# A change to a kernel

A Trainium2 kernel in raw Bass. Each change is traced through the code before it is run; then its result is given, and at the end why.

## The inputs

The reference program's inputs, by name, type and shape:

~~~text
x: float32 [16, 128, 256]
ctx_2048: float32 [16, 128, 256]
L0_attn_wq: float32 [256, 256]
L0_attn_wk: float32 [256, 256]
L0_attn_wv: float32 [256, 256]
L0_attn_wo: float32 [256, 256]
L0_attn_bern_u: float32 [1, 16]
L0_ffn_router_w: float32 [32, 256]
L0_ffn_e_bias: float32 [32]
L0_ffn_W_gate: float32 [32, 256, 128]
L0_ffn_W_up: float32 [32, 256, 128]
L0_ffn_W_down: float32 [32, 128, 256]
L0_ffn_shared_gate: float32 [256, 256]
L0_ffn_shared_up: float32 [256, 256]
L0_ffn_shared_down: float32 [256, 256]
L1_attn_W_key: float32 [64, 256]
L1_attn_W_value: float32 [64, 256]
L1_attn_W_output: float32 [256, 64]
L1_attn_W_shift: float32 [256, 256]
L1_attn_gate: float32 [256]
L1_attn_time_decay: float32 [64]
L1_attn_time_first: float32 [64]
L1_attn_ln_gamma: float32 [256]
L1_attn_ln_beta: float32 [256]
L1_ffn_router_w: float32 [256, 8]
L1_ffn_gate_up_w: float32 [8, 256, 256]
L1_ffn_down_w: float32 [8, 128, 256]
L1_ffn_shared_gate_w: float32 [256, 128]
L1_ffn_shared_up_w: float32 [256, 128]
L1_ffn_shared_down_w: float32 [128, 256]
~~~

## The kernel

This version passes the check below. Parts that the changes do not touch are left out, as marked.

~~~python
from contextlib import ExitStack
import concourse.bass as bass
from concourse import mybir
F32 = mybir.dt.float32
BF16 = mybir.dt.bfloat16
I32 = mybir.dt.int32
U32 = mybir.dt.uint32
ALU = mybir.AluOpType
ACT = mybir.ActivationFunctionType
AX = mybir.AxisListType
NB, T, D = 16, 128, 256
KT = D // 128
# ... lines 13 to 19 left out
HX = 8
DX = T // HX
TERMS = 6
QPART = (0, 1, 2, 0, 1, 0)
KPART = (0, 0, 0, 1, 1, 2)
NSTACK = TERMS * DX
# ... lines 26 to 52 left out
EX0, TOP0, GROUPS, TOPG = 32, 4, 8, 3
CAP = -(-5 * NB * T // (4 * EX0))
SLOTS = EX0 * CAP
# ... lines 56 to 58 left out
NS = 64
EX1, TOP1, I1 = 8, 2, 128
EXS = EX1 + 1
def await_count(eng, sem, count):
    if isinstance(count, int) and count <= 0:
# ... lines 64 to 67 left out
def live(n, k, total=NB):
    return not isinstance(n, int) or 0 <= n - k < total
def seen(n, k=0):
    return min(n - k, NB - 1) + 1 if isinstance(n, int) else n - k + 1
class Count:
    def __init__(self, sem):
        self.sem, self.base, self.n = sem, 0, 0
    def did(self, ins):
        ins.then_inc(self.sem, 1)
        self.n += 1
    def sync(self, eng):
        await_count(eng, self.sem, self.base + self.n)
def pipeline(eng, step, head, unroll, last_phase, count=None, per_step=0, total=NB,
             past=0, per_turn=None):
# ... lines 82 to 99 left out
        count.base, count.n = base + turns * n0, 0
    for n in range(total, total + last_phase):
        peeled(n)
def decoder_kernel(nc, A, out):
    with ExitStack() as ctx:
        def keep(name, shape, dt=F32):
            return ctx.enter_context(nc.sbuf_tensor(name, shape, dt))
        def sem(name):
            return ctx.enter_context(nc.semaphore(name))
        bank = ctx.enter_context(nc.psum_tensor("bank", [128, 8, 512], F32))
        x_sb = keep("x_sb", [128, NB, D])
        moments = keep("moments", [128, NB, 2])
        mean_var = keep("mean_var", [128, 2, 2])
        zero_eps = keep("zero_eps", [128, 2])
        rstd = keep("rstd", [128, NB])
        minus_half = keep("minus_half", [128, 1])
        bn6 = keep("bn6", [128, 3, 6])
        const = keep("const", [128, CONST_COLS])
        def table(name, rows=128):
# ... lines 119 to 125 stand in the diff
        x_ready = sem("x_ready")
        out_stored = sem("out_stored")
        dve_chain, act_chain = Count(sem("dve_done")), Count(sem("act_done"))
        NBUF = 4
        STACK_DMAS = 6
        PART_DMAS = 6
# ... lines 132 to 138 left out
        k_stack = keep("k_stack", [128, NBUF, HX, D], BF16)
# ... lines 140 to 151 left out
        pad_ready = sem("pad_ready")
# ... lines 153 to 160 left out
        def sb(name, shape, dt=F32):
            return scope.enter_context(nc.sbuf_tensor(name, shape, dt))
        wqk = sb("wqk", [128, KT, 2 * D])
        wv = sb("wv", [128, KT, D])
        wo = sb("wo", [128, KT, D])
        rope_cos, rope_sin = table("rope_cos"), table("rope_sin")
        key_of_head = table("key_of_head")
        spread = table("spread", NK0)
        pick3 = table("pick3", NK0)
# ... lines 170 to 175 stand in the diff
        a_v = sb("a_v", [NK0, 2, D])
        a_rot = sb("a_rot", [128, 2 * D])
        a_cos = sb("a_cos", [128, 2 * D])
        a_qk = sb("a_qk", [128, 2, 2 * D])
        a_qT = sb("a_qT", [128, 2, KT, T])
# ... lines 181 to 187 left out
        a_vp = sb("a_vp", [NK0, H0, 32])
# ... lines 189 to 217 left out
        RING = 8
        wgu = sb("wgu", [128, EXS, KT, 2 * I0])
        wdn = sb("wdn", [128, EXS, D])
        m_wr = sb("m_wr", [128, KT, EX0])
        m_wgu = sb("m_wgu", [128, KT, 2 * SH0])
        m_wdn = sb("m_wdn", [128, KT, D])
# ... lines 224 to 227 left out
        m_bias = sb("m_bias", [128, EX0])
# ... lines 229 to 258 left out
        GB = 4
        g_y = sb("g_y", [128, GB, TOP0, D])
        xp_dram = nc.dram_tensor("xp_dram", (SLOTS, D), F32).ap()
        y_dram = nc.dram_tensor("y_dram", (SLOTS + 1, D), F32).ap()
        m_w_loaded = sem("m_w_loaded")
        ring_in = [sem(f"ring_in{i}") for i in range(RING)]
        slots_zero, y_zero, y_used = sem("slots_zero"), sem("y_zero"), sem("y_used")
# ... lines 266 to 278 left out
        y_in = [sem(f"y_in{i}") for i in range(GB)]
        f_wshift = sb("f_wshift", [128, KT, D])
        f_wkv = sb("f_wkv", [128, 2, KT, 2 * NS])
        f_wo = sb("f_wo", [NS, D])
        f_gate = sb("f_gate", [128, 2, D])
        f_affine = sb("f_affine", [128, 2, KT])
        f_time = sb("f_time", [NS, 4])
# ... lines 286 to 299 left out
        (f_loaded, f_pe, f_h_ready, f_hT_in_psum, f_hT_ready, f_shift_in_psum, f_xs_ready, f_var_ready,
         f_rstd_ready, f_z_ready, f_zT_in_psum, f_zT_ready, f_kv_in_psum, f_k_ready, f_wkvx_ready,
         f_state_ready, f_out_in_psum, f_gate_exp, f_setup) = (sem(x) for x in (
             "f_loaded", "f_pe", "f_h_ready", "f_hT_in_psum", "f_hT_ready", "f_shift_in_psum",
# ... lines 304 to 330 left out
        def stats(dve, count, b, ready=None, way=0):
            hold(dve)
            count.did(nc.vector.bn_stats(bn6[:, way, :], x_sb[:, b, :]))
            count.sync(dve)
            hold(dve)
            count.did(nc.vector.bn_aggr(mean_var[:, way, :], bn6[:, way, :]))
            count.sync(dve)
            nc.vector.tensor_tensor(moments[:, b, :], mean_var[:, way, :], zero_eps[:, :],
                                    ALU.add).then_inc(ready or stats_ready, 1)
        def pool_rstd(pool, b, done, stats_of=None, ready=None):
            await_count(pool, stats_of or stats_ready, done + b + 1)
            nc.gpsimd.tensor_tensor(rstd[:, bass.ds(b, 1)], moments[:, b, 1:2], minus_half[:, 0:1],
                                    ALU.pow).then_inc(ready or rstd_ready, 1)
        s_bank = bank[:, 4:8, 0:4 * NK0].rearrange("p b (h k) -> p b h k", h=4)
        def attn_tensor(pe):
            def step(n, u, uses):
# ... lines 347 to 362 left out
                if live(n, 0):
                    pe.wait_ge(a_h_ready, n + 1)
                    await_count(pe, x_ready, n - 3)
# ... lines 366 to 387 left out
                if live(n, 2):
                    pe.wait_ge(a_e3_ready, n - 1)
                    await_count(pe, x_ready, seen(n, 3))
# ... lines 391 to 406 left out
                if live(n, 2):
# ... lines 408 to 410 left out
                    for g in range(KT):
                        for den in range(2):
                            col = (den * KT + g) * T
                            for odd in range(2):
                                for j in range(4):
                                    h = HG * g + 2 * j + odd
                                    w = half_ones[0:NK0, odd, :] if den else a_vp[:, h, :]
# ... lines 418 to 463 left out
        def attn_vector(dve):
            count = dve_chain
            def step(n, u, uses):
                p0, p1, p2, p3 = u % 2, (u - 1) % 2, u % 2, (u - 1) % 2
                if live(n, 0):
                    dve.wait_ge(rstd_ready, n + 1)
                    await_count(dve, a_hT_in_psum, n - 1)
                    nc.vector.tensor_scalar(a_h[:, p0, :], x_sb[:, n, :], moments[:, n, 0:1],
                                            rstd[:, bass.ds(n, 1)], ALU.subtract, ALU.mult).then_inc(a_h_ready, 1)
                if live(n, 1):
# ... lines 474 to 476 left out
                    for c0, c1, k0 in ((0, SINK, 0), (SINK, NK0, REC0)):
                        w = c1 - c0
                        nc.vector.tensor_tensor(
                            a_kb[:, p1, :, :, c0:c1],
                            kT[:, :, k0:k0 + w].unsqueeze(2).to_broadcast([128, KT, HG, w]),
                            key_of_head.unsqueeze(1).unsqueeze(3).to_broadcast([128, KT, HG, w]),
                            ALU.mult).then_inc(a_kb_ready, 1)
                if live(n, 3):
                    b = n - 3
                    dve.wait_ge(a_out_in_psum, n - 2)
                    nc.vector.tensor_tensor(x_sb[:, b, :], bank[:, 0, 0:D], x_sb[:, b, :],
                                            ALU.add).then_inc(x_ready, 1)
                if live(n, 2):
                    dve.wait_ge(a_pT_ready, 4 * (n - 1))
                    await_count(dve, a_spread_in_psum, n - 2)
                    nc.vector.tensor_tensor(
                        a_e3[:, :, :], a_pT[:, :, T - 1].unsqueeze(1).to_broadcast([NK0, 3, H0]),
                        pick3.unsqueeze(2).to_broadcast([NK0, 3, H0]),
                        ALU.mult).then_inc(a_e3_ready, 1)
                if live(n, 0):
# ... lines 497 to 502 left out
                    for c, s in ((0, half), (half, 0)):
                        count.did(nc.vector.tensor_tensor(
                            rot[:, :, c:c + half], raw[:, :, s:s + half],
                            rope_sin[:, c:c + half].unsqueeze(1).to_broadcast([128, heads, half]),
                            ALU.mult))
                    count.did(nc.vector.tensor_tensor(
                        a_cos[:, :].rearrange("p (h c) -> p h c", h=heads), raw,
                        rope_cos.unsqueeze(1).to_broadcast([128, heads, HD0]), ALU.mult))
                    count.sync(dve)
                    nc.vector.tensor_tensor(a_qk[:, p0, :], a_cos[:, :], a_rot[:, :],
                                            ALU.add).then_inc(a_qk_ready, 1)
                if live(n, 2):
# ... lines 515 to 519 left out
                    count.did(nc.vector.scalar_tensor_tensor(
                        a_lim[:, 1, :], sums[:, 2, :], 1e-6, a_lim[:, 0, :], ALU.mult, ALU.add))
# ... lines 522 to 524 left out
                    count.did(nc.vector.tensor_tensor(a_lim[:, 0, :], a_lim[:, 2, :], sums[:, 0, :],
                                                      ALU.is_lt))
                    count.sync(dve)
                    count.did(nc.vector.tensor_tensor(
                        a_add[:, :].rearrange("p (h c) -> p h c", h=H0),
                        bank[0:NK0, 0, 0:D].rearrange("p (h c) -> p h c", h=H0),
# ... lines 531 to 536 stand in the diff
                        nc.vector.tensor_tensor(
                            a_vp[:, :, :].rearrange("p (j o) c -> p j o c", o=2)[
                                :, :, odd, HD0 * odd:HD0 * odd + HD0],
                            pick[0], pick[1], ALU.add).then_inc(a_vp_ready, 1)
                if live(n, 1):
                    dve.wait_ge(a_s_in_psum, n)
# ... lines 543 to 546 left out
                    nc.vector.tensor_tensor(
                        a_p[:, p1].rearrange("p (b h) k -> p b h k", b=4), s_bank,
                        a_max[:, :].rearrange("p (b h) -> p b h", b=4).unsqueeze(3)
                        .to_broadcast([128, 4, 4, NK0]), ALU.subtract).then_inc(a_s_shifted, 1)
                if live(n, 3):
                    dve.wait_ge(x_ready, n - 2)
                    stats(dve, count, n - 3)
                if live(n, 2):
                    dve.wait_ge(a_inv_ready, n - 1)
                    await_count(dve, a_out_in_psum, n - 3)
                    nc.vector.tensor_tensor(a_oT[:, p2].rearrange("p t c -> p (t c)"),
# ... lines 558 to 579 stand in the diff
            S = cross
            SPLIT, WEIGH, past = cross_phases(layer)
            rows = NSTACK + (3 if layer == 0 else 0)
            def weigh(n, u, odd):
                pe.wait_ge(S["e_ready"], HX * (n + past - WEIGH) + 4 + 4 * odd)
                for half in range(2):
# ... lines 586 to 592 left out
            def step(n, u, uses):
                c = n + past
                buf = (u - WEIGH) % NBUF
                if live(n, WEIGH):
                    pe.wait_ge(S["stack_in"][buf], 16 * STACK_DMAS * uses(WEIGH, NBUF))
                    if layer == 0:
                        pe.wait_ge(S["neg_in"][buf], 16 * uses(WEIGH, NBUF))
                for i in range(HX):
                    if live(n, WEIGH):
                        await_count(pe, S["e_ready"], HX * (c - WEIGH) + i - 1)
                        for half in range(2):
                            mm = nc.tensor.matmul(
                                bank[:, 2 + i % 2, half * D:half * D + D],
                                k_stack[0:rows, buf, ORDER[i], half * 128:half * 128 + 128],
                                q_stack[0:rows, buf, ORDER[i], :], start=True, stop=True)
                        mm.then_inc(S["sT_in_psum"], 1)
                    if layer == 0 and live(n, 2):
# ... lines 610 to 612 left out
                        for half in range(2):
                            mm = nc.tensor.matmul(
                                bank[:, i % 2, half * D:half * D + D],
                                q_stack[0:NSTACK, (u - 2) % NBUF, i, half * 128:half * 128 + 128],
                                k_stack[0:NSTACK, (u - 2) % NBUF, i, :], start=True, stop=True)
                        mm.then_inc(S["s_in_psum"], 1)
                    if layer == 1 and i == 3 and live(n, 0):
# ... lines 620 to 623 left out
                    if i == 5 and live(n, WEIGH):
                        pe.wait_ge(S["vT_ready"], 2 * (c - WEIGH + 1))
                        await_count(pe, x_ready, done + n - WEIGH)
                        weigh(n, u, 0)
                if layer == 0 and live(n, 2):
                    pe.wait_ge(S["max_ready"], HX * (n - 1))
                    await_count(pe, S["neg_ready"], n - 2)
                    nc.tensor.transpose(bank[0:2 * HX, 4, 0:128],
                                        c_max[:, u % 2].rearrange("p h a -> p (h a)"),
                                        ident).then_inc(S["maxT_in_psum"], 1)
# ... lines 634 to 640 stand in the diff
            SPLIT, WEIGH, past = cross_phases(layer)
            count = act_chain
            scale = DX ** -0.5 if layer == 0 else 5.0
            src = c_raw if layer == 0 else c_unit
            per_step = 1 if layer == 0 else 2
            def step(n, u, uses):
                c = n + past
                ps = (u - SPLIT) % 2
                def part(k):
# ... lines 650 to 653 left out
                    elif layer == 0:
# ... lines 655 to 662 left out
                if layer == 1 and live(n, SPLIT):
# ... lines 664 to 668 left out
                for i in range(HX):
# ... lines 670 to 674 left out
                    if i == 1 and live(n, WEIGH + 1):
                        act.wait_ge(S["pv_done"], 2 * (c - WEIGH))
                        await_count(act, x_ready, done + n - WEIGH - 1)
# ... lines 678 to 685 left out
        def cross_vector(dve, layer, done, rdone):
            S = cross
            SPLIT, WEIGH, past = cross_phases(layer)
            count = dve_chain
            def step(n, u, uses):
                c = n + past
                p0, p1 = u % 2, (u - 1) % 2
                if layer == 1 and live(n, 1):
# ... lines 694 to 697 left out
                if live(n, 0):
                    dve.wait_ge(rstd_ready, rdone + n + 1)
                    if layer == 0:
# ... lines 701 to 703 left out
                    nc.vector.tensor_scalar(
                        c_raw[:, p0, 0:D], x_sb[:, n, :], moments[:, n, 0:1],
                        rstd[:, bass.ds(n, 1)], ALU.subtract, ALU.mult).then_inc(S["h_ready"], 1)
                if layer == 0 and live(n, 3):
# ... lines 708 to 719 left out
                for i in range(HX):
                    if layer == 0 and live(n, 2):
# ... lines 722 to 727 left out
                    if i == 3 and live(n, WEIGH + 1):
# ... lines 729 to 732 left out
                        nc.vector.tensor_tensor(x_sb[:, b, :], c_att[:, :], x_sb[:, b, :],
                                                ALU.add).then_inc(x_ready, 1)
                        dve.wait_ge(x_ready, done + b + 1)
                        stats(dve, count, b)
                if layer == 1 and live(n, 0):
# ... lines 738 to 741 left out
            pipeline(dve, step, 8, 4, WEIGH + 1, count, 3 + (3 if layer == 0 else 0), past=past)
        def cross_gpsimd(pool, layer, done, rdone):
            S = cross
            SPLIT, WEIGH, past = cross_phases(layer)
            src = c_raw if layer == 0 else c_unit
            def step(n, u, uses):
                c = n + past
                p0, ps, pv = u % 2, (u - SPLIT) % 2, (u - WEIGH + 1) % 2
                if layer == 1 and live(n, 0):
# ... lines 751 to 767 left out
                            c_vT[:, pv].rearrange("p a (j o) c -> p a j o c", o=2)[
                                :, :, :, odd, DX * odd:DX * odd + DX],
                            pick[:, :, :, odd, :]).then_inc(S["vT_ready"], 1)
                if live(n, SPLIT):
                    pool.wait_ge(S["mid"], c - SPLIT + 1)
                    nc.gpsimd.tensor_tensor(c_rest[:, ps, :], c_rest[:, ps, :], c_part[:, ps, 1, :],
# ... lines 774 to 779 stand in the diff
            SPLIT, WEIGH, past = cross_phases(layer)
            LOAD = SPLIT + 1
            def step(n, u, uses):
                c = n + past
                p0, ps, pl, pv, p1 = (u - x & 1 for x in (0, SPLIT, LOAD, WEIGH - 1, 1))
                if live(n, 0):
                    if layer == 0:
# ... lines 787 to 789 left out
                    sp.dma_start(c_raw[:, p0, D:2 * D],
                                 A["context"][bass.ds(n, 1)].rearrange("b t d -> (b t) d")
                                 ).then_inc(S["ctx_in"][p0], 16)
                if live(n, WEIGH - 1):
                    await_count(sp, S["vT_ready"], 2 * (c - WEIGH))
                    sp.dma_start(c_vT_in[:, pv],
                                 A["contextT"][bass.ds(n - WEIGH + 1, 1)].rearrange(
                                     "b (a p) t -> p (b a) t", p=128)).then_inc(S["vT_in"][pv], 16)
                if layer == 0 and live(n, 3):
# ... lines 799 to 803 left out
                if live(n, LOAD):
# ... lines 805 to 808 left out
                    for a, (stack, parts) in enumerate(((q_stack, QPART), (k_stack, KPART))):
                        for r0, r1 in ((0, 3), (3, 5), (5, 6)):
                            rows = part_dram[pl, a, parts[r0] * DX:(parts[r1 - 1] + 1) * DX]
                            if parts[r0] == parts[r1 - 1]:
                                rows = rows.rearrange("d h m -> d (h m)").unsqueeze(0).to_broadcast(
# ... lines 814 to 818 left out
                for k, part_ready in enumerate(("hi", "mid", "lo")):
# ... lines 820 to 829 left out
                    if k == 0 and layer == 0 and live(n, 3):
                        sp.wait_ge(S["neg_stored"], 16 * (n - 2))
                        sp.dma_start(
                            q_stack[NSTACK:NSTACK + 3, (u - 3) % NBUF, :, :].rearrange(
# ... lines 834 to 836 left out
        def shared_tensor(pe, done):
            def step(n, u, uses):
# ... lines 839 to 845 left out
                if live(n, 1):
                    pe.wait_ge(m_hT_ready, n)
                    await_count(pe, m_hid_ready, n - 2)
                    for t in range(KT):
                        mm = nc.tensor.matmul(bank[:, SGU[(u - 1) % 2], :], m_hT[:, (u - 1) % 2, t, :],
                                              m_wgu[:, t, :], start=(t == 0), stop=(t == KT - 1))
# ... lines 852 to 859 left out
                if live(n, 0):
                    pe.wait_ge(m_hT_ready, n + 1)
                    await_count(pe, m_s_ready, n)
                    for t in range(KT):
                        mm = nc.tensor.matmul(bank[:, 1, 0:EX0], m_hT[:, u % 2, t, :],
                                              m_wr[:, t, :], start=(t == 0), stop=(t == KT - 1))
                    mm.then_inc(m_logit_in_psum, 1)
                if live(n, 2):
                    pe.wait_ge(m_hidT_ready, n - 1)
                    await_count(pe, x_ready, done + n - 2)
                    for t in range(KT):
                        mm = nc.tensor.matmul(bank[:, 4, 0:D], m_hidT[:, t, :], m_wdn[:, t, :],
                                              start=(t == 0), stop=(t == KT - 1))
                    mm.then_inc(m_out_in_psum, 1)
                if live(n, RG) and u % RG == 2:
# ... lines 875 to 877 left out
                    nc.tensor.matmul(rank, table("before"), r_chosen[:, :, :], start=True, stop=False)
                    for b in range(RG - 1):
                        nc.tensor.matmul(rank[:, b + 1:RG, :], ones,
                                         r_chosen[:, b:b + 1, :].to_broadcast([128, RG - 1 - b, EX0]),
                                         start=False, stop=False)
                    nc.tensor.matmul(rank, ones, r_seen[:, :].unsqueeze(1).to_broadcast([128, RG, EX0]),
                                     start=False, stop=True).then_inc(m_rank_in_psum, 1)
            pe.wait_ge(x_ready, done)
            pe.wait_ge(m_w_loaded, 16 * 4)
            pipeline(pe, step, RG, RG, RG)
        def shared_scalar(act, done):
# ... lines 889 to 910 left out
            act.wait_ge(x_ready, done)
            nc.scalar.preload_act_table(ACT.Sigmoid)
            pipeline(act, step, RG, RG, 2)
        def shared_vector(dve, done):
# ... lines 915 to 934 left out
            def groups_chosen(n, uses):
                dve.wait_ge(m_s_ready, n)
                count.did(tt(r_sc[:, :, :], r_score[:, :, :],
                             m_bias[:, :].unsqueeze(1).to_broadcast([128, RG, EX0]), ALU.add))
# ... lines 939 to 949 left out
                seq(tt(g[4], g[4], g[5], ALU.add))
                hold(dve)
                top8()
            def experts_chosen():
                for k in range(TOPG):
                    count.did(tt(r_hot[:, :, k, 0:GROUPS],
                                 iota[:, 0:GROUPS].unsqueeze(1).to_broadcast([128, RG, GROUPS]),
                                 r_pick[:, :, k:k + 1].to_broadcast([128, RG, GROUPS]), ALU.is_equal))
                count.sync(dve)
                seq(nc.vector.tensor_reduce(g[0], r_hot[:, :, 0:TOPG, 0:GROUPS].rearrange(
                    "p b k g -> p b g k"), AX.X, ALU.add))
                seq(tt(of, of, g[0].unsqueeze(3).to_broadcast([128, RG, GROUPS, EX0 // GROUPS]), ALU.mult))
                seq(ts(r_sc[:, :, :], r_sc[:, :, :], 0.0, None, ALU.add))
                hold(dve)
                top8()
            def weights(n, uses):
                for k in range(TOP0):
                    count.did(tt(r_hot[:, :, k, :], iota.unsqueeze(1).to_broadcast([128, RG, EX0]),
                                 r_pick[:, :, k:k + 1].to_broadcast([128, RG, EX0]), ALU.is_equal))
                count.sync(dve)
                nc.vector.tensor_reduce(r_chosen[:, :, :], r_hot[:, :, :, :].rearrange("p b k e -> p b e k"),
                                        AX.X, ALU.add).then_inc(m_hot_ready, 1)
                seq(tt(r_t[:, :, :, :], r_hot[:, :, :, :],
                       r_own[:, :, :].unsqueeze(2).to_broadcast([128, RG, TOP0, EX0]), ALU.mult))
                seq(nc.vector.tensor_reduce(r_w[:, :, :], r_t[:, :, :, :], AX.X, ALU.add))
                seq(nc.vector.tensor_reduce(r_sum[:, :], r_w[:, :, :], AX.X, ALU.add))
                seq(ts(r_sum[:, :], r_sum[:, :], 1e-20, None, ALU.add))
                seq(nc.vector.reciprocal(r_sum[:, :], r_sum[:, :]))
                seq(ts(r_sum[:, :], r_sum[:, :], 2.5, None, ALU.mult))
                count.did(tt(m_w[:, bass.ds(n - RG - 2, RG), :], r_w[:, :, :],
                             r_sum[:, :].unsqueeze(2).to_broadcast([128, RG, TOP0]), ALU.mult))
# ... lines 981 to 997 left out
            def step(n, u, uses):
                nonlocal experts
                if live(n, 0):
                    dve.wait_ge(rstd_ready, done + n + 1)
                    await_count(dve, m_hT_in_psum, n - 1)
                    await_count(dve, m_h_ready, n - 1)
                    nc.vector.tensor_scalar(
                        m_hc[:, u % 2, :], x_sb[:, n, :], moments[:, n, 0:1],
                        rstd[:, bass.ds(n, 1)], ALU.subtract, ALU.mult).then_inc(m_h_ready, 1)
                if live(n, 3):
                    dve.wait_ge(m_out_in_psum, n - 2)
                    nc.vector.tensor_tensor(x_sb[:, n - 3, :], bank[:, 4, 0:D], x_sb[:, n - 3, :],
                                            ALU.add).then_inc(x_ready, 1)
# ... lines 1011 to 1030 left out
            dve.wait_ge(m_w_loaded, 16 * 4)
# ... lines 1032 to 1034 left out
        def dispatch_gpsimd(pool):
            pool.wait_ge(slots_zero, 16 * 6)
# ... lines 1037 to 1045 left out
        def expert_tensor(pe):
            def step(n, u, uses):
# ... lines 1048 to 1055 left out
                if live(n, 1, EX0):
                    pe.wait_ge(d_xT_ready, n)
                    pe.wait_ge(ring_in[(u - 1) % RING], 32 * uses(1, RING))
# ... lines 1059 to 1111 left out
        def expert_sync(sp):
            def step(n, u, uses):
                if live(n, 0, EX0):
                    await_count(sp, d_xT_in_psum, n - XBUF + 1)
                    sp.dma_start(d_x[:, u % XBUF, :],
                                 xp_dram[bass.ds(n * CAP, CAP), :]).then_inc(d_x_in[u % XBUF], 16)
# ... lines 1118 to 1125 left out
        def load_expert(sp, e, u):
            sp.dma_start(wgu[:, u % RING, :, :],
                         A["W_gu"][bass.ds(e, 1)].rearrange("e (t p) i -> p (e t) i", p=128)
                         ).then_inc(ring_in[u % RING], 16)
            sp.dma_start(wdn[:, u % RING, :],
                         A["W_down"][bass.ds(e, 1)].rearrange("e p o -> p (e o)")).then_inc(ring_in[u % RING], 16)
        SHIFTED, KV = (1, 5), (3, 6)
        def shift_tensor(pe, done):
            def step(n, u, uses):
                p1 = (u - 1) % 2
                if live(n, 5):
                    pe.wait_ge(f_state_ready, n - 4)
                    await_count(pe, x_ready, done + n - 5)
# ... lines 1139 to 1170 left out
            pe.wait_ge(x_ready, done)
            pe.wait_ge(d_y_ready, EX0)
            pe.wait_ge(f_loaded, 16 * 8)
# ... lines 1174 to 1180 left out
        def shift_scalar(act, done):
            count = act_chain
            def step(n, u, uses):
                p0, p1 = u % 2, (u - 1) % 2
                if live(n, 4):
# ... lines 1186 to 1195 left out
                    nc.scalar.activation(e, e, ACT.Exp, scale=f_time[:, 3:4]).then_inc(f_k_ready, 1)
# ... lines 1197 to 1209 left out
            act.wait_ge(x_ready, done)
            act.wait_ge(f_loaded, 16 * 8)
            gate = f_gate[:, 0, :]
# ... lines 1213 to 1218 left out
            nc.scalar.activation(gate, gate, ACT.Exp, scale=-1.0).then_inc(f_gate_exp, 1)
            act.wait_ge(f_setup, 1)
            pipeline(act, step, 8, 4, 4, count, 3)
        def shift_vector(dve, done, rdone):
            count = dve_chain
            def step(n, u, uses):
# ... lines 1225 to 1231 left out
                if live(n, 1):
                    dve.wait_ge(collect_rstd, n)
                    await_count(dve, f_hT_in_psum, n - 2)
                    nc.vector.tensor_scalar(
                        f_h[:, p1, :], x_sb[:, n - 1, :], moments[:, n - 1, 0:1],
                        rstd[:, bass.ds(n - 1, 1)], ALU.subtract, ALU.mult).then_inc(f_h_ready, 1)
                if live(n, 2):
                    dve.wait_ge(f_shift_in_psum, n - 1)
                    await_count(dve, f_z_ready, n - 3)
                    nc.vector.tensor_tensor(f_xs[:, p0, :], bank[:, SHIFTED[p0], 0:D], f_part[:, p0, :],
                                            ALU.add).then_inc(f_xs_ready, 1)
                if live(n, 5):
                    dve.wait_ge(f_out_in_psum, n - 4)
                    nc.vector.tensor_tensor(x_sb[:, n - 5, :], bank[:, 4, 0:D], x_sb[:, n - 5, :],
                                            ALU.add).then_inc(x_ready, 1)
                if live(n, 4):
                    dve.wait_ge(f_k_ready, n - 3)
                    nc.vector.scalar_tensor_tensor(f_wkvx[:, :], bank[0:NS, KV[p0], T:2 * T], f_bias[:, 1:2],
                                                   f_k[:, p0, :], ALU.add, ALU.mult).then_inc(f_wkvx_ready, 1)
# ... lines 1251 to 1262 left out
                if live(n, 4):
                    dve.wait_ge(f_wkvx_ready, n - 3)
                    await_count(dve, f_out_in_psum, n - 5)
                    nc.vector.tensor_tensor_scan(f_state[:, p0, :], f_decay[:, :], f_wkvx[:, :], 0.0,
                                                 ALU.mult, ALU.add).then_inc(f_state_ready, 1)
                if live(n, 2):
                    count.sync(dve)
                    nc.vector.tensor_scalar(f_var[:, p0:p0 + 1], f_mom[:, p0, 1:2], EPS, None,
                                            ALU.add).then_inc(f_var_ready, 1)
                if live(n, 5):
                    dve.wait_ge(x_ready, done + n - 4)
                    stats(dve, count, n - 5)
                if live(n, 0):
                    dve.wait_ge(y_in[u % GB], 16 * TOP0 * uses(0, GB))
# ... lines 1277 to 1292 left out
            for t in range(KT):
                count.did(tt(f_wshift[:, t, :], f_wshift[:, t, :], f_gate[:, 0, :], ALU.mult))
                count.did(ts(f_wkv[:, 1, t, :], f_wkv[:, 0, t, :], f_affine[:, 0, t:t + 1], None, ALU.mult))
            count.did(ts(f_decay[:, :], table("ones", NS), f_time[:, 2:3], None, ALU.mult))
            seq(ts(f_time[:, 3:4], f_time[:, 3:4], -1.0, None, ALU.mult))
# ... lines 1298 to 1301 left out
        def shift_gpsimd(pool, done, rdone):
            def gather(n, k):
                if n >= NB:
                    return
                if k == 0:
                    await_count(pool, y_used, n - GB + 1)
                pool.indirect_dma_start(
                    out=g_y[:, n % GB, k, :], out_offset=None, in_=y_dram,
                    in_offset=bass.IndirectOffsetOnAxis(ap=m_slot[:, n, k:k + 1], axis=0),
                    bounds_check=SLOTS, oob_is_err=False).then_inc(y_in[n % GB], 16)
            for p in range(2):
                pool.wait_ge(y_stored[p], 16 * (EX0 // 2))
            pool.wait_ge(slots_zero, 16 * 6)
# ... lines 1315 to 1317 left out
            for n in range(NB + 5):
                gather(n + 2, 0)
                if live(n, 2):
# ... lines 1321 to 1323 left out
                    nc.gpsimd.tensor_tensor(f_rstd[:, p0:p0 + 1], f_var[:, p0:p0 + 1], minus_half[:, 0:1],
                                            ALU.pow).then_inc(f_rstd_ready, 1)
                gather(n + 2, 1)
                if live(n, 5):
                    pool_rstd(pool, n - 5, rdone)
                gather(n + 2, 2)
                gather(n + 2, 3)
                if live(n, 0):
                    pool_rstd(pool, n, 0, collect_stats, collect_rstd)
        def pair_experts(i):
            return range(2 * i, min(2 * i + 2, EXS))
        def mlp_tensor(pe, done):
# ... lines 1336 to 1343 left out
            def step(n, u, uses):
                for i in range(PAIRS):
# ... lines 1346 to 1355 left out
                    if live(n, 3):
                        pe.wait_ge(l_hidT_ready, PAIRS * (n - 3) + min(i, PAIRS - 2) + 1)
                        if i == 0:
                            await_count(pe, x_ready, done + n - 4)
# ... lines 1360 to 1384 left out
            pe.wait_ge(x_ready, done)
# ... lines 1386 to 1426 left out
        def mlp_vector(dve, done, rdone):
            count = dve_chain
            def step(n, u, uses):
                if live(n, 0):
                    dve.wait_ge(rstd_ready, rdone + n + 1)
                    await_count(dve, l_hT_in_psum, n - 1)
                    nc.vector.tensor_scalar(
                        l_h[:, u % 2, :], x_sb[:, n, :], moments[:, n, 0:1],
                        rstd[:, bass.ds(n, 1)], ALU.subtract, ALU.mult).then_inc(l_h_ready, 1)
# ... lines 1436 to 1440 left out
                for i in range(PAIRS):
# ... lines 1442 to 1481 left out
                    if i == 1 and live(n, 4):
                        dve.wait_ge(l_out_in_psum, n - 3)
                        nc.vector.tensor_tensor(x_sb[:, n - 4, :], bank[:, 6 + u % 2, 0:D],
                                                x_sb[:, n - 4, :], ALU.add).then_inc(x_ready, 1)
# ... lines 1486 to 1488 left out
        def mlp_gpsimd(pool):
            def step(n, u, uses):
                if live(n, 1):
                    pool.wait_ge(l_top_ready, n)
                    await_count(pool, l_hid_ready, PAIRS * (n - 2))
# ... lines 1494 to 1499 stand in the diff
            cross_tensor(pe, 0, NB, NB)
            shared_tensor(pe, 2 * NB)
            expert_tensor(pe)
            shift_tensor(pe, 3 * NB)
            cross_tensor(pe, 1, 4 * NB, 3 * NB)
# ... lines 1505 to 1522 left out
            mlp_vector(dve, 5 * NB, 4 * NB)
        @block.gpsimd
        def _(pool):
            nc.gpsimd.memset(minus_half[:, :], -0.5).then_inc(const_ready, 1)
            nc.gpsimd.memset(zero_eps[:, 0:1], 0.0).then_inc(const_ready, 1)
# ... lines 1528 to 1537 stand in the diff
            cross_gpsimd(pool, 1, 4 * NB, 3 * NB)
            mlp_gpsimd(pool)
# ... lines 1540 to 1572 stand in the diff
            sp.dma_start(l_wr[:, :, :], A["router1"].rearrange("(t p) o -> p t o", p=128)
                         ).then_inc(l_loaded, 16)
            for t in range(KT):
                sp.dma_start(wgu[:, 0:EX1, t, :],
                             A["gate_up"][:, t * 128:(t + 1) * 128, :].rearrange("e p i -> p e i")
                             ).then_inc(l_loaded, 16)
            sp.dma_start(wgu[:, EX1], A["shared1_gu"].rearrange("(t p) i -> p t i", p=128)
                         ).then_inc(l_loaded, 16)
            sp.dma_start(wdn[:, 0:EX1, :], A["down"].rearrange("e p o -> p e o")).then_inc(l_loaded, 16)
            sp.dma_start(wdn[:, EX1, :], A["shared1_down"]).then_inc(l_loaded, 16)
            cross_sync(sp, 1, 4 * NB, 3 * NB)
            for q in range(NB // 2):
                sp.wait_ge(x_ready, 5 * NB + 2 * q + 2)
                sp.dma_start(out[2 * q:2 * q + 2].rearrange("b t d -> t b d"),
                             x_sb[:, 2 * q:2 * q + 2, :]).then_inc(out_stored, 16)
            sp.wait_ge(out_stored, 16 * (NB // 2))
def kernel(**inputs):
# ... lines 1590 to 1595 left out
    arrays, A = {}, {}
    for name, a in laid.items():
        a = np.ascontiguousarray(a)
        arrays[f"in_{name}"] = a
        A[name] = nc.dram_tensor(f"in_{name}", a.shape, mb.dt.from_np(a.dtype), kind="ExternalInput").ap()
    out = nc.dram_tensor("out_0", (NB, T, D), F32, kind="ExternalOutput").ap()
    decoder_kernel(nc, A, out)
    r = run_bass_kernel_spmd(nc, [arrays], core_ids=[0])
    return r.results[0]["out_0"]
def layout(inputs):
    import numpy as np
    i = {k: np.asarray(v) for k, v in inputs.items()}
    return {
        "x": i["x"], "context": i["ctx_2048"], "contextT": i["ctx_2048"].transpose(0, 2, 1), "const": constants(),
        "wqT": i["L0_attn_wq"].T, "wkT": i["L0_attn_wk"].T, "wvT": i["L0_attn_wv"].T,
        "routerT": i["L0_ffn_router_w"].T, "e_bias": i["L0_ffn_e_bias"][None],
        "shared_guT": np.concatenate([i["L0_ffn_shared_gate"].T, i["L0_ffn_shared_up"].T], axis=1),
        "shared_downT": i["L0_ffn_shared_down"].T,
        "W_gu": np.concatenate([i["L0_ffn_W_gate"], i["L0_ffn_W_up"]], axis=2),
        "W_down": i["L0_ffn_W_down"],
        "shiftT": i["L1_attn_W_shift"].T,
        "kvT": np.concatenate([i["L1_attn_W_key"].T, i["L1_attn_W_value"].T], axis=1),
        "outT": i["L1_attn_W_output"].T, "gate": i["L1_attn_gate"][None],
        "ln_gamma": i["L1_attn_ln_gamma"].reshape(KT, 128).T,
        "ln_beta": i["L1_attn_ln_beta"].reshape(KT, 128).T,
        "time_decay": i["L1_attn_time_decay"][:, None], "time_first": i["L1_attn_time_first"][:, None],
# ... lines 1622 to 1626 left out
~~~

## The check

Each version is built for the chip and then run in the instruction-level simulator with its race detector on. The run must end, and the outputs must be finite and agree with the reference within bounds. A version can fail by a data race, a semaphore race, a deadlock, NaN or inf, wrong values, a read of memory that it has not written, or a refusal by the build. The simulator fills memory that was never written with NaN and refuses most reads of bytes that still belong to an earlier tile.

## Change 1, to the kernel above

~~~diff
--- before.py
+++ after.py
@@ -119,7 +119,7 @@
             at, width = CONST_AT[name]
             return const[0:rows, at:at + width]
         ident = table("ident")
-        x_loaded = sem("x_loaded")
+        x_loaded = [sem(f"x_loaded{i}") for i in range(4)]
         const_loaded = sem("const_loaded")
         stats_ready = sem("stats_ready")
         rstd_ready = sem("rstd_ready")
@@ -170,6 +170,8 @@
         ones = table("ones")
         half_ones = table("half_ones").rearrange("p (o c) -> p o c", o=2)
         bern = sb("bern", [NK0, 3, H0])
+        in_bn6 = sb("in_bn6", [128, 4, 4, 6])
+        in_moments = sb("in_moments", [128, 4, 4, 2])
         a_h = sb("a_h", [128, 2, D])
         a_hT = sb("a_hT", [128, 2, KT, T])
         a_hTk = sb("a_hTk", [128, 2, KT, NK0])
@@ -531,6 +533,7 @@
                         a_lim[:, 0, :].unsqueeze(2).to_broadcast([NK0, H0, HD0]), ALU.mult))
                     count.sync(dve)
                     await_count(dve, a_o_in_psum, n - 2)
+                    dve.wait_ge(pad_ready, 1)
                     for odd in range(2):
                         pick = [x.rearrange("p (j o c) -> p j o c", o=2, c=HD0)[:, :, odd, :]
                                 for x in (a_add[:, :], a_v[:, p2, :])]
@@ -558,22 +561,29 @@
                                             bank[:, 3, 0:KT * T], a_inv[:, :],
                                             ALU.mult).then_inc(a_oT_ready, 1)
             dve.wait_ge(const_ready, 3)
+            for q in range(4):
+                dve.wait_ge(x_loaded[q], 16)
+                for b in range(4):
+                    count.did(nc.vector.bn_stats(in_bn6[:, q, b, :], x_sb[:, 4 * q + b, :]))
+                count.sync(dve)
+                for b in range(4):
+                    count.did(nc.vector.bn_aggr(in_moments[:, q, b, :], in_bn6[:, q, b, :]))
+                count.sync(dve)
+                nc.vector.tensor_tensor(moments[:, 4 * q:4 * q + 4, :], in_moments[:, q],
+                                        zero_eps[:, :].unsqueeze(1).to_broadcast([128, 4, 2]),
+                                        ALU.add).then_inc(stats_ready, 4)
             dve.wait_ge(w_loaded, 16 * 5)
             dve.wait_ge(const_loaded, 16)
             count.did(nc.vector.tensor_scalar(bern[:, 1, :], bern[:, 0, :], 1.0, 1e30, ALU.is_ge, ALU.mult))
-            count.did(nc.vector.memset(a_vp[:, :, :], 0.0))
-            nc.vector.memset(k_stack[NSTACK:NSTACK + 3, :, :, :], 1.0).then_inc(pad_ready, 1)
             count.sync(dve)
             count.did(nc.vector.tensor_tensor(bern[:, 2, :], bern[:, 0, :], bern[:, 1, :], ALU.add))
-            for b in range(NB):
-                dve.wait_ge(x_loaded, 16 * (b // 4 + 1))
-                if b:
-                    dve.wait_ge(stats_ready, b)
-                stats(dve, count, b)
             pipeline(dve, step, 4, 2, 3, count, 3 + 5 + 1 + 2)
         def attn_gpsimd(pool):
-            for b in range(NB):
-                pool_rstd(pool, b, 0)
+            for q in range(4):
+                pool.wait_ge(stats_ready, 4 * q + 4)
+                nc.gpsimd.tensor_tensor(rstd[:, 4 * q:4 * q + 4], moments[:, 4 * q:4 * q + 4, 1],
+                                        minus_half[:, 0:1].to_broadcast([128, 4]),
+                                        ALU.pow).then_inc(rstd_ready, 4)
         def cross_phases(layer):
             return (0, 4, 0) if layer == 0 else (1, 3, NB)
         def cross_tensor(pe, layer, done, rdone):
@@ -634,7 +644,7 @@
                 if live(n, WEIGH):
                     weigh(n, u, 1)
             pe.wait_ge(x_ready, done)
-            pe.wait_ge(pad_ready, 2)
+            pe.wait_ge(pad_ready, 3)
             pipeline(pe, step, 8, 4, WEIGH, past=past)
         def cross_scalar(act, layer, done, rdone):
             S = cross
@@ -774,6 +784,8 @@
                                             ALU.subtract).then_inc(S["rest2"], 1)
                 if live(n, WEIGH + 1):
                     pool_rstd(pool, n - WEIGH - 1, rdone + NB)
+                if layer == 0 and isinstance(n, int) and n < 8:
+                    load_mlp_inputs(pool, n)
             pipeline(pool, step, 8, 4, WEIGH + 1, past=past)
         def cross_sync(sp, layer, done, rdone):
             S = cross
@@ -1494,6 +1506,36 @@
                     nc.gpsimd.tensor_tensor(l_p[:, (u - 1) % 2, 0:EX1], l_mask[:, 0, :], l_mask[:, 1, :],
                                             ALU.add).then_inc(l_p_ready, 1)
             pipeline(pool, step, 4, 4, 1)
+        def load_x(sp, q):
+            sp.dma_start(x_sb[:, 4 * q:4 * q + 4, :],
+                         A["x"][4 * q:4 * q + 4].rearrange("b t d -> t b d")).then_inc(x_loaded[q], 16)
+        def load_mlp_inputs(pool, n):
+            if n == 0:
+                pool.wait_ge(x_ready, NB)
+                for t, name in ((m_wr, "routerT"), (m_wgu, "shared_guT"), (m_wdn, "shared_downT")):
+                    pool.dma_start(t[:, :, :], A[name].rearrange("(t p) o -> p t o", p=128)
+                                   ).then_inc(m_w_loaded, 16)
+                pool.dma_start(m_bias[:, :], A["e_bias"].to_broadcast([128, EX0])).then_inc(m_w_loaded, 16)
+                nc.gpsimd.memset(g_y[:, :, :, :], 0.0).then_inc(y_zero, 1)
+            elif n == 1:
+                pool.wait_ge(y_zero, 1)
+                pool.dma_start(y_dram[SLOTS:SLOTS + 1, :], g_y[0:1, 0, 0, :]).then_inc(slots_zero, 16)
+                for i in range(5):
+                    pool.dma_start(xp_dram[bass.ds(i * 512, 512), :].rearrange("(p r) d -> p (r d)", p=128),
+                                   g_y[:, i % GB].rearrange("p k d -> p (k d)")).then_inc(slots_zero, 16)
+            elif n <= 5:
+                for e in range(2 * (n - 2), 2 * (n - 1)):
+                    load_expert(pool, e, e)
+            elif n == 6:
+                for t, name in ((f_wshift[:, :, :], "shiftT"), (f_wkv[:, 0], "kvT")):
+                    pool.dma_start(t, A[name].rearrange("(t p) o -> p t o", p=128)).then_inc(f_loaded, 16)
+                pool.dma_start(f_wo[:, :], A["outT"]).then_inc(f_loaded, 16)
+                pool.dma_start(f_gate[:, 0, :], A["gate"].to_broadcast([128, D])).then_inc(f_loaded, 16)
+            elif n == 7:
+                for i, name in enumerate(("ln_gamma", "ln_beta")):
+                    pool.dma_start(f_affine[:, i, :], A[name]).then_inc(f_loaded, 16)
+                for i, name in enumerate(("time_decay", "time_first")):
+                    pool.dma_start(f_time[:, i:i + 1], A[name]).then_inc(f_loaded, 16)
         @block.tensor
         def _(pe):
             attn_tensor(pe)
@@ -1528,10 +1570,12 @@
             nc.gpsimd.memset(zero_eps[:, 1:2], EPS).then_inc(const_ready, 1)
             pool.wait_ge(const_ready, 3)
             attn_gpsimd(pool)
+            nc.gpsimd.memset(a_vp[:, :, :], 0.0).then_inc(pad_ready, 1)
             nc.gpsimd.memset(c_vT[:, :, :, :, :], 0.0).then_inc(pad_ready, 1)
+            pool.wait_ge(pad_ready, 2)
+            nc.gpsimd.memset(k_stack[NSTACK:NSTACK + 3, :, :, :], 1.0).then_inc(pad_ready, 1)
             for b in range(NB):
                 pool_rstd(pool, b, NB)
-            nc.gpsimd.memset(g_y[:, :, :, :], 0.0).then_inc(y_zero, 1)
             cross_gpsimd(pool, 0, NB, NB)
             dispatch_gpsimd(pool)
             shift_gpsimd(pool, 3 * NB, 3 * NB)
@@ -1540,33 +1584,13 @@
         @block.sync
         def _(sp):
             sp.dma_start(const[:, :], A["const"]).then_inc(const_loaded, 16)
-            for q in range(4):
-                sp.dma_start(x_sb[:, 4 * q:4 * q + 4, :],
-                             A["x"][4 * q:4 * q + 4].rearrange("b t d -> t b d")).then_inc(x_loaded, 16)
+            load_x(sp, 0)
             for t, name in ((wqk[:, :, 0:D], "wqT"), (wqk[:, :, D:2 * D], "wkT"), (wv[:, :, :], "wvT"),
                             (wo[:, :, :], "woT")):
                 sp.dma_start(t, A[name].rearrange("(t p) o -> p t o", p=128)).then_inc(w_loaded, 16)
             sp.dma_start(bern[:, 0, :], A["bern_u"].to_broadcast([NK0, H0])).then_inc(w_loaded, 16)
-            sp.wait_ge(x_ready, NB)
-            for t, name in ((m_wr, "routerT"), (m_wgu, "shared_guT"), (m_wdn, "shared_downT")):
-                sp.dma_start(t[:, :, :], A[name].rearrange("(t p) o -> p t o", p=128)
-                             ).then_inc(m_w_loaded, 16)
-            sp.dma_start(m_bias[:, :], A["e_bias"].to_broadcast([128, EX0])).then_inc(m_w_loaded, 16)
-            for e in range(RING):
-                load_expert(sp, e, e)
-            for t, name in ((f_wshift[:, :, :], "shiftT"), (f_wkv[:, 0], "kvT")):
-                sp.dma_start(t, A[name].rearrange("(t p) o -> p t o", p=128)).then_inc(f_loaded, 16)
-            sp.dma_start(f_wo[:, :], A["outT"]).then_inc(f_loaded, 16)
-            sp.dma_start(f_gate[:, 0, :], A["gate"].to_broadcast([128, D])).then_inc(f_loaded, 16)
-            for i, name in enumerate(("ln_gamma", "ln_beta")):
-                sp.dma_start(f_affine[:, i, :], A[name]).then_inc(f_loaded, 16)
-            for i, name in enumerate(("time_decay", "time_first")):
-                sp.dma_start(f_time[:, i:i + 1], A[name]).then_inc(f_loaded, 16)
-            sp.wait_ge(y_zero, 1)
-            sp.dma_start(y_dram[SLOTS:SLOTS + 1, :], g_y[0:1, 0, 0, :]).then_inc(slots_zero, 16)
-            for i in range(5):
-                sp.dma_start(xp_dram[bass.ds(i * 512, 512), :].rearrange("(p r) d -> p (r d)", p=128),
-                             g_y[:, i % GB].rearrange("p k d -> p (k d)")).then_inc(slots_zero, 16)
+            for q in range(1, 4):
+                load_x(sp, q)
             cross_sync(sp, 0, NB, NB)
             expert_sync(sp)
             sp.wait_ge(d_y_in_psum, EX0)
~~~

### Trace

1. The hunks, in order.
- `x_loaded` becomes four semaphores.
- New SBUF tensors `in_bn6` [128,4,4,6] and `in_moments` [128,4,4,2].
- `attn_vector` gains `dve.wait_ge(pad_ready, 1)` before the `a_vp` writes.
- The Vector prologue computes statistics four blocks at a time and raises `stats_ready` by 4. The memsets of `a_vp` and `k_stack` leave Vector.
- `attn_gpsimd` computes `rstd` in fours and raises `rstd_ready` by 4.
- `cross_tensor` waits for `pad_ready` 3 instead of 2.
- `cross_gpsimd` calls `load_mlp_inputs(pool, n)` for n < 8 in layer 0.
- New `load_x` and `load_mlp_inputs`. These touch `m_w_loaded`, `y_zero`, `slots_zero`, `ring_in`, `f_loaded`, `g_y`, `xp_dram` and `y_dram`.
- The GpSimd block gains the memsets of `a_vp` and `k_stack`, plus a wait for `pad_ready` 2. It loses the `g_y` memset.
- The Sync block reorders the x loads and loses the MLP loads.

2. `x_loaded[q]`. Each semaphore gets one DMA of +16 and one wait, `dve.wait_ge(x_loaded[q], 16)`. All four waits stand before `pipeline(dve, ...)`, so every later Vector read of `x_sb` follows its load. `w_loaded` still gets five DMAs against `16 * 5`.

3. Prologue chain. The two new tensors take 384 + 128 bytes a partition. With `base` = 0, q = 0 runs four `bn_stats`, syncs at 4, runs four `bn_aggr`, syncs at 8, then does the add. q = 3 syncs at 28 and 32. Each q has its own slice of both tensors, so no slice is rewritten. `zero_eps` is covered by `dve.wait_ge(const_ready, 3)`.

The removed loop held `dve.wait_ge(stats_ready, b)`, which guarded the reuse of `mean_var[:, 0]`. The first `stats` call in the pipeline now has no prologue access to that tensor before it.

Does the Vector read of `moments[:, n, 0:1]` follow the add? It waits for `rstd_ready` n+1, which the GpSimd instruction raises only after `stats_ready` 4q+4. That chain orders it.

4. Increments of 4. `stats_ready` takes the values 4, 8, 12, 16, all from Vector, and GpSimd waits for exactly those values. `rstd_ready` takes 4, 8, 12, 16, all from GpSimd. The Vector wait for n+1 gives n=0 → 1, met only by the first +4. It gives n=5 → 6, met by the second, and n=15 → 16. Both totals are 16, so `pool_rstd(pool, b, NB)` still waits for 17+b.

The Trainium skill's overview page "Trainium Kernel Development and Optimization" gives 1 as the increment for compute semaphores. The new lines use 4. Whether the builder refuses this is not shown in the printed lines, so the risk stays open without a finding.

5. `pad_ready`, increments. Before the change there were two: Vector's `k_stack` memset and GpSimd's `c_vT` memset. The only printed wait was for the total, 2. After the change GpSimd issues:
- `memset(a_vp...).then_inc(pad_ready, 1)`
- `memset(c_vT...).then_inc(pad_ready, 1)`, with no wait between the two
- `pool.wait_ge(pad_ready, 2)`
- `memset(k_stack...).then_inc(pad_ready, 1)`

The wait for 2 needs both of the first memsets, because the third is held behind it. The Tensor wait for 3 is the total, in both layers. These two waits can be met in one way only.

6. `pad_ready`, the wait for 1. Vector passes `dve.wait_ge(pad_ready, 1)` at n = 2 and then writes the diagonal blocks of `a_vp`. The value 1 must therefore mean that the `a_vp` memset is complete. Could the `c_vT` memset supply the first increment instead?

The Trainium skill's "GPSIMD Engine Reference" says that every core receives the same instruction and starts the next one when its own share of the current one is done. It also says an instruction completes only when all eight cores are done, idle ones included. Its warning concerns a Pool instruction reading what another core wrote in the preceding one, and these memsets read nothing.

For writes, though, it ties completion to the write stream having drained. It does not state that two consecutive instructions post their completions in order. Per-core FIFO makes that order the natural one: every core handles `a_vp` before `c_vT`. The same single-engine counting is what `rstd_ready` needs in step 4, where consecutive GpSimd instructions raise one semaphore and Vector waits for intermediate values. The wait for 1 is met by the `a_vp` memset as long as completions from one engine are in order. This is the weakest link so far.

7. `a_vp`, other accesses. Tensor reads `a_vp[:, h, :]` after Vector's writes, through `a_vp_ready`, whose wait is in lines left out. Those writes follow the memset, so the zero halves are written first.

Is there a cycle? The memset follows `attn_gpsimd`, which needs only `stats_ready` 16, and the Vector prologue raises that without any wait on GpSimd beyond `const_ready`. There is no cycle.

8. `k_stack` memset on GpSimd. NSTACK = 6 × 16 = 96, so it writes partitions 96 to 98 in BF16 in SBUF, starting on a quadrant boundary. The DMAs into `k_stack` fill terms 0 to 5, rows 0 to 95, so they are disjoint from it. Tensor reads rows 0:99 behind the wait for 3.

9. The `bern` chain. `bern[:, 1, :]` is counted at 33 and synced, and `bern[:, 2, :]` is counted at 34. In the passing code the `count.sync` inside `stats` followed that write before the pipeline began. That loop is gone. The first step, n = 0, still executes `count.sync(dve)` after the rope products, which waits for base + n and so includes instruction 34. The Vector uses of `bern` belong to `live(n, 2)`, in lines left out. How `pipeline` carries the count forward is left out too. The prologue total changes from 3 + 32 to 32 + 2, and `Count` tracks it.

10. `load_mlp_inputs`. `pipeline(pool, step, 8, 4, ...)` has head 8, so n = 0 to 7 arrive as integers. The body of `pipeline` is left out. The later integer steps are 16 and above, which the `n < 8` test excludes.
- n = 0 waits for `x_ready` 16, the same gate Sync used, and issues four DMAs against `16 * 4`.
- n = 1 issues 1 + 5 DMAs against `16 * 6`, behind `y_zero`.
- n = 2 to 5 load experts (0,1), (2,3), (4,5), (6,7), which is RING = 8, with 32 on each `ring_in`.
- n = 6 and 7 issue 4 + 4 DMAs against `16 * 8`.

CAP = 10240/128 = 80 and SLOTS = 2560 = 5 × 512. Each source `g_y[:, i % 4]` holds 4 × 256 elements a partition, which matches. No DMA casts.

11. The `g_y` memset moves later, behind `x_ready` 16. Its readers wait for `y_zero`, and the gathers that overwrite it wait for `slots_zero` 96. `ring_in` is now raised from the GpSimd queue first and from Sync on refills. The refill waits are left out and unchanged. Each refill has to follow Tensor's use of the slot, and Tensor's use follows the wait for 32.

Sync no longer executes `sp.wait_ge(x_ready, NB)` before `cross_sync`. Its loads into `c_raw[:, p0, D:2 * D]` have their layer-0 wait in lines left out. No printed line has attention touching `c_raw`.

12. Weighing. No count disagrees, no cycle appears, and every new tensor is written before it is read. The riskiest new access is Vector's write of `a_vp` against the GpSimd memset. It is closed by `dve.wait_ge(pad_ready, 1)`, with that memset issued first among the `pad_ready` increments. The remaining risks are a refusal of the +4 increments, a semaphore-race report on that wait, and the unseen wait at the head of `cross_sync`. The forecast is a pass.

Verdict before the run: it passes the check (chance of passing: 62 in 100).

### Result

The version failed with a data race.

~~~text
RaceCondition: Serialization hazard (Pool instruction with Q7 core 0 writing SBUF partitions 96-111 then Pool instruction with Q7 core 6 writing SBUF partitions 96-111): the earlier instruction is Pool instruction #15 and engine Pool is only synchronized with Pool instructions through #14 when the current instruction issues; two Q7 cores both reading, or both writing, the same 16 SBUF partitions at the same time can corrupt data and hang the Pool engine (seen on trn2 hardware). Make the Pool engine wait for the earlier instruction's completion before it issues the current one.
Earlier instruction:
I-10399 :  PL Memset wait:S[pad_ready]>=2 out=[dt.bfloat16@k_stack_set+786432:[[8192, 3], [1, 8192]]] mode=Const constant=16256  update:S[pad_ready]++1
Current instruction:
I-10401 :  PL TensorTensor wait:S[stats_ready]>=17 out=[dt.float32@rstd_set:[[16, 128], [1, 1]]] in=[dt.float32@moments_set+1:[[32, 128], [1, 1]], dt.float32@minus_half_set:[[1, 128], [1, 1]]] op=AluOpType.pow  update:S[rstd_ready]++1
~~~

## Trying a fix

The change moved the `k_stack` memset from Vector to Pool. It writes three partitions from NSTACK = 6 × 16 = 96. The Q7 cores are counted from the operand's start partition, so core 0 writes 96 to 98. This is Pool instruction #15. The next instruction, `pool_rstd(pool, 0, NB)`, writes `rstd` on 128 partitions from 0, so core 6 owns 96-111. It waits only for `stats_ready` 17, and nothing makes Pool wait for #15. `pool.wait_ge(pad_ready, 2)` covers earlier instructions, through #14; Tensor's wait for 3 does not hold Pool. A repair needs Pool to wait for `pad_ready` 3 between the memset and the loop, which covers all later Pool work. The other memsets are not named in the message; `a_vp`, `c_vT` and `g_y` take their full slices, so they start at partition 0.

~~~diff
--- before.py
+++ after.py
@@ -1575,4 +1575,5 @@
             pool.wait_ge(pad_ready, 2)
             nc.gpsimd.memset(k_stack[NSTACK:NSTACK + 3, :, :, :], 1.0).then_inc(pad_ready, 1)
+            pool.wait_ge(pad_ready, 3)
             for b in range(NB):
                 pool_rstd(pool, b, NB)
~~~

The third `pad_ready` increment belongs to the `k_stack` memset, so the wait for 3 holds the first `pool_rstd` until core 0 is done. All three increments come from earlier Pool instructions, so no cycle arises, and no count or space total changes. The remaining risk is a second fault that this one hid, most likely in the moved Pool loads or at the head of `cross_sync`, where a left-out wait matters. A pass is the likelier outcome. Chance of passing: 84 in 100.

The patched version stopped with an error in the simulator.

~~~text
RuntimeError: Attempt to update semaphore #173 ring_in0 but it's being used by a software dma
~~~

### A second try, on top of the first

The Q7 fault is gone and another one that it hid now shows. The message says that `ring_in0` is updated although a software DMA uses it. `load_mlp_inputs` calls `load_expert(pool, e, e)`, so the first two loads of each ring slot are software DMAs that raise `ring_in[u % RING]`. The refills, likely in the left-out lines of `expert_sync`, raise the same semaphore from Sync by hardware DMA; the trace's step 11 names this mix without a finding. The repair must give each `ring_in` one kind of queue. Tensor waits for `32 * uses(1, RING)` on one semaphore, so the first loads return to Sync, behind `x_ready` NB and after `cross_sync`, leaving its head free. In the printed lines `m_w_loaded`, `slots_zero` and `f_loaded` are raised by Pool DMAs alone, so those moves stay.

~~~diff
--- before.py
+++ after.py
@@ -1524,7 +1524,4 @@
                     pool.dma_start(xp_dram[bass.ds(i * 512, 512), :].rearrange("(p r) d -> p (r d)", p=128),
                                    g_y[:, i % GB].rearrange("p k d -> p (k d)")).then_inc(slots_zero, 16)
-            elif n <= 5:
-                for e in range(2 * (n - 2), 2 * (n - 1)):
-                    load_expert(pool, e, e)
             elif n == 6:
                 for t, name in ((f_wshift[:, :, :], "shiftT"), (f_wkv[:, 0], "kvT")):
@@ -1594,4 +1591,7 @@
                 load_x(sp, q)
             cross_sync(sp, 0, NB, NB)
+            sp.wait_ge(x_ready, NB)
+            for e in range(RING):
+                load_expert(sp, e, e)
             expert_sync(sp)
             sp.wait_ge(d_y_in_psum, EX0)
~~~

Every printed `ring_in` update now comes from Sync, still 32 per expert, before the refills, so Tensor's counts hold. No earlier printed wait needs `ring_in`, so placing the loads after `cross_sync` closes no cycle, and `x_ready` NB keeps the old gate on `wgu` and `wdn`. The risks are a left-out update that mixes queues on `f_loaded`, `m_w_loaded` or `slots_zero`, and a race later in the run that neither earlier run reached. A pass is likelier than not. Chance of passing: 80 in 100.

The patched version passed the check.

The patched version passed the check, though it was not run on a chip. Both patches cure their faults: Pool waits for the `k_stack` memset, and the printed `ring_in` updates come from Sync alone. The price is that the eight expert loads leave Pool, and Sync issues them only after it has issued its layer-0 cross DMAs. That Sync refills `ring_in` is a guess at left-out lines.

## Why change 1 failed

The first message gives the rule: two Q7 cores must not both read, or both write, the same 16 SBUF partitions at once, even in different tensors. Before the change this memset ran on Vector, so no such pair arose. The second points to another, which the simulator enforces: a semaphore in use by software DMAs takes no update from anything else. Sync alone made the first loads before the change.

On trn2 the first fault has been seen to corrupt data and hang the engine; whether the cores meet depends on timing.

The trace in hindsight. Step 8 visited the faulty line and noted "it writes partitions 96 to 98 in BF16 in SBUF, starting on a quadrant boundary". It checked other users of `k_stack` but not the next Pool instruction, `pool_rstd(pool, b, NB)`.

The printed code gave a sign. `pool.wait_ge(pad_ready, 2)` stands before this memset although the memset shares no data with `a_vp` or `c_vT`, and no matching wait follows it. Step 5 read that line only as semaphore arithmetic. Step 6 dismissed the cross-core warning with "these memsets read nothing", for the first two memsets only.

Step 11 saw `ring_in` raised from the GpSimd queue first and from Sync later, but asked only about the order of the refills, not whether the two kinds of DMA may share a semaphore.

Step 12 named the wrong access as riskiest. The increments of 4 and `dve.wait_ge(pad_ready, 1)`, which it listed as risks, remain in the patched version. The counts in steps 2 to 5 and 9 recount correctly.

To carry over. When a compute instruction is moved onto GpSimd, check it against every Pool instruction, before or after it, that no wait on completion separates from it. Count the Q7 cores from each operand's start partition. If different cores both write, or both read, the same 16 SBUF partitions, Pool needs a wait that covers the earlier instruction's completion, or an explicit drain, before the later one, even when the tensors differ. When a DMA is moved onto GpSimd, check also that nothing but software DMAs raises its semaphore.
